# Second on-chip key/value projection per turn, with a later loop start, wider staging buffers and a single product buffer

A Trainium2 kernel in raw Bass, reviewed for correctness before it was run.

## The reference

~~~python
import numpy as np
import jax
import jax.numpy as jnp
def _softmax(x, axis=-1):
    return jax.nn.softmax(x, axis=axis)
def _gelu(x):
    return jax.nn.gelu(x, approximate=True)
def _silu(x):
    return jax.nn.silu(x)
def _sigmoid(x):
    return jax.nn.sigmoid(x)
def _layernorm(x, axis=-1, eps=1e-05):
    m = jnp.mean(x, axis=axis, keepdims=True)
    v = jnp.var(x, axis=axis, keepdims=True)
    return (x - m) / jnp.sqrt(v + eps)
def _scatter_add(tgt, idx, src, axis=0):
    return tgt.at[idx].add(src)
def _segment_sum(src, seg, n):
    return jax.ops.segment_sum(src, seg, n)
kernel_name = 'mk_gnn_resnorm_d1_gnn_r8_697fc6'
def setup_inputs(seed: int=0):
    np.random.seed(seed)
    _w = jnp.asarray
    def _rec_inputs():
        import jax
        import jax.numpy as jnp
        _gk = jax.random.key(seed)
        x = -0.0003713 + 1 * jax.random.normal(jax.random.fold_in(_gk, 1), (6250, 256), jnp.float32)
        src = jax.random.randint(jax.random.fold_in(_gk, 2), (100000,), 0, 6250, jnp.int32)
        dst = jax.random.randint(jax.random.fold_in(_gk, 3), (100000,), 0, 6250, jnp.int32)
        _o = jnp.argsort(dst, stable=True)
        src = src[_o]
        dst = dst[_o]
        return (x, src, dst)
    x, src, dst = _rec_inputs()
    def _L0_gnn_setup():
        import jax, jax.numpy as jnp
        import numpy as np
        import math
        N_NODES = 6250
        N_EDGES = 200000
        C = 256
        H = 8
        HD = C // H
        def _layernorm(x, g, b, eps=1e-05):
            mu = jnp.mean(x, axis=-1, keepdims=True)
            var = jnp.mean(jnp.square(x - mu), axis=-1, keepdims=True)
            return (x - mu) * jax.lax.rsqrt(var + eps) * g + b
        key = jax.random.key(seed)
        ks = jax.random.split(key, 16)
        s = 0.02
        d = {'feat': jax.random.normal(ks[0], (N_NODES, C), jnp.float32), 'edge_src': jax.random.randint(ks[1], (N_EDGES,), 0, N_NODES), 'edge_dst': jax.random.randint(ks[2], (N_EDGES,), 0, N_NODES), 'Wq': jax.random.normal(ks[3], (C, C), jnp.float32) * s, 'bq': jnp.zeros((C,), jnp.float32), 'Wk': jax.random.normal(ks[4], (C, C), jnp.float32) * s, 'bk': jnp.zeros((C,), jnp.float32), 'Wv': jax.random.normal(ks[5], (C, C), jnp.float32) * s, 'bv': jnp.zeros((C,), jnp.float32), 'Wp': jax.random.normal(ks[6], (C, C), jnp.float32) * s, 'bp': jnp.zeros((C,), jnp.float32), 'ln_g': jnp.ones((C,), jnp.float32), 'ln_b': jnp.zeros((C,), jnp.float32), 'W1': jax.random.normal(ks[7], (4 * C, C), jnp.float32) * s, 'b1': jnp.zeros((4 * C,), jnp.float32), 'W2': jax.random.normal(ks[8], (C, 4 * C), jnp.float32) * s, 'b2': jnp.zeros((C,), jnp.float32)}
        return d
    _L0_gnn_all = _L0_gnn_setup()
    _L0_gnn_in = {k: v for k, v in _L0_gnn_all.items() if k in ('Wq', 'bq', 'Wk', 'bk', 'Wv', 'bv', 'Wp', 'bp', 'ln_g', 'ln_b', 'W1', 'b1', 'W2', 'b2')}
    del _L0_gnn_all
    return {'x': x, 'src': src, 'dst': dst, 'L0_gnn_Wq': _L0_gnn_in['Wq'], 'L0_gnn_bq': _L0_gnn_in['bq'], 'L0_gnn_Wk': _L0_gnn_in['Wk'], 'L0_gnn_bk': _L0_gnn_in['bk'], 'L0_gnn_Wv': _L0_gnn_in['Wv'], 'L0_gnn_bv': _L0_gnn_in['bv'], 'L0_gnn_Wp': _L0_gnn_in['Wp'], 'L0_gnn_bp': _L0_gnn_in['bp'], 'L0_gnn_ln_g': _L0_gnn_in['ln_g'], 'L0_gnn_ln_b': _L0_gnn_in['ln_b'], 'L0_gnn_W1': _L0_gnn_in['W1'], 'L0_gnn_b1': _L0_gnn_in['b1'], 'L0_gnn_W2': _L0_gnn_in['W2'], 'L0_gnn_b2': _L0_gnn_in['b2']}
def reference(x, src, dst, L0_gnn_Wq, L0_gnn_bq, L0_gnn_Wk, L0_gnn_bk, L0_gnn_Wv, L0_gnn_bv, L0_gnn_Wp, L0_gnn_bp, L0_gnn_ln_g, L0_gnn_ln_b, L0_gnn_W1, L0_gnn_b1, L0_gnn_W2, L0_gnn_b2):
    import jax
    import jax.numpy as jnp
    def _L0_gnn_ref(feat, edge_src, edge_dst, Wq, bq, Wk, bk, Wv, bv, Wp, bp, ln_g, ln_b, W1, b1, W2, b2):
        import jax, jax.numpy as jnp
        import numpy as np
        import math
        N_NODES = 6250
        N_EDGES = 200000
        C = 256
        H = 8
        HD = C // H
        def _layernorm(x, g, b, eps=1e-05):
            mu = jnp.mean(x, axis=-1, keepdims=True)
            var = jnp.mean(jnp.square(x - mu), axis=-1, keepdims=True)
            return (x - mu) * jax.lax.rsqrt(var + eps) * g + b
        n = feat.shape[0]
        q = (feat @ Wq.T + bq).reshape(n, H, HD)
        k = (feat @ Wk.T + bk).reshape(n, H, HD)
        v = (feat @ Wv.T + bv).reshape(n, H, HD)
        score = jnp.einsum('ehd,ehd->eh', q[edge_dst], k[edge_src])
        score = jnp.clip(score / math.sqrt(HD), -10.0, 10.0)
        smax = jax.ops.segment_max(score, edge_dst, num_segments=n)
        smax = jnp.where(jnp.isfinite(smax), smax, 0.0)
        ex = jnp.exp(score - smax[edge_dst])
        den = jax.ops.segment_sum(ex, edge_dst, num_segments=n)
        alpha = ex / den[edge_dst]
        wv = jax.ops.segment_sum(alpha[:, :, None] * v[edge_src], edge_dst, num_segments=n).reshape(n, C)
        y = wv @ Wp.T + bp
        x = feat + y
        h = _layernorm(x, ln_g, ln_b)
        h = jax.nn.gelu(h @ W1.T + b1, approximate=False) @ W2.T + b2
        return x + h
    x = _layernorm(x + _L0_gnn_ref(x, src, dst, L0_gnn_Wq, L0_gnn_bq, L0_gnn_Wk, L0_gnn_bk, L0_gnn_Wv, L0_gnn_bv, L0_gnn_Wp, L0_gnn_bp, L0_gnn_ln_g, L0_gnn_ln_b, L0_gnn_W1, L0_gnn_b1, L0_gnn_W2, L0_gnn_b2), axis=-1)
    return x
_drawn_inputs = setup_inputs
def setup_inputs(seed=0):
    import zlib
    import numpy as np
    out = dict(_drawn_inputs(seed))
    spreads = {'L0_gnn_bq': (0.0, 0.8),
     'L0_gnn_bk': (0.0, 0.8),
     'L0_gnn_bv': (0.0, 0.504),
     'L0_gnn_bp': (0.0, 0.1),
     'L0_gnn_ln_g': (1.0, 0.6),
     'L0_gnn_ln_b': (0.0, 0.8),
     'L0_gnn_b1': (0.0, 0.485),
     'L0_gnn_b2': (0.0, 0.1)}
    factors = {'L0_gnn_Wq': 8.0, 'L0_gnn_Wk': 8.0, 'L0_gnn_Wv': 4.196, 'L0_gnn_Wp': 2.694}
    for name, (base, spread) in spreads.items():
        noise = np.random.default_rng([zlib.crc32(name.encode()), seed]).standard_normal(out[name].shape)
        drawn = base * np.exp(spread * noise) if base else spread * noise
        out[name] = jnp.asarray(drawn.astype(out[name].dtype))
    for name, factor in factors.items():
        out[name] = (out[name] * factor).astype(out[name].dtype)
    return out
~~~

## The kernel before

This version passed the check below.

Parts that the change does not touch are left out, as marked.

~~~python
import concourse.bass as bass
from concourse import mybir
from contextlib import ExitStack
P = 128
C, H = 256, 8
HD = C // H
HIDDEN = 4 * C
KC = C // P
FC = HIDDEN // P
ACC = C + H
KVW = 2 * C + H
TILES = 4
SLOTS = 8
HALF_TURN = SLOTS // 2
HALF = 16
WIN = 32
WINDOW_STARTS = (0, 10, 25, 41)
PAIR_TILES = 2 * TILES
STORE_ROWS = 80
FIRST_OUT = WIN
CLIP = 10.0
SCALE = float(HD) ** -0.5
EPS = 1e-5
ROOT_SHARE = float(C) ** -0.5
ROOT_STEPS = 3 + 3 + 5 + 1
NORM_STEPS = 2 + ROOT_STEPS
ROOT_MAGIC = float(0x5F3759DF)
NO_NODE = 1 << 20
SB = 2 * P
X_SLOTS = 9
ST_SLOTS = 4
EARLY_Q = 2
CHECK_FROM = 3
CHECK_STEPS = 13
BIAS_SPLIT = (14, 16, 18)
X_TILE = TILES - 1
X_FIRST = 3
X_ODD = 7
X_SLOT = 7
EX_COL = 0
IOTA_COL = 2 * TILES * H
GENERAL_STEPS = 15 + FC + 2 * NORM_STEPS
def configure(nodes, edges):
    global NODES, EDGES, BATCHES, PAIRS, TURNS, HALVES, EDGE_COLS, FULL_TILES, REST
    global UNITS, ROWS, SUPERBLOCKS, FIRST_ROWS, WINDOWS, CHECKED, Q_UNITS, Q_CHECKED, LAST_TILES
    global KV_HALVES, LOOPED, LOOP_FROM, X_TURN, X_TILES, X_EARLY
    NODES, EDGES = nodes, edges
    HALVES = -(-edges // (P * HALF))
    BATCHES = HALVES * HALF // TILES
    PAIRS = BATCHES // 2
    TURNS = -(-(BATCHES + 3) // SLOTS)
    LOOPED = max(TURNS - 7, 0) // 2
    LOOP_FROM = 6 if LOOPED else TURNS - 1
    X_TURN = 2 if LOOPED else TURNS
    X_EARLY = X_FIRST + X_ODD
    X_TILES = [(0, 0, 3), (0, 1, 2), (0, 1, 3)]
    X_TILES += [divmod(2 * p + 5, SLOTS) + (X_TILE,) for p in range(X_ODD)]
    X_TILES += [(turn, X_SLOT, X_TILE) for turn in range(TURNS) if x_turn(turn)]
    EDGE_COLS = BATCHES * TILES
    FULL_TILES, REST = divmod(edges, P)
    UNITS = max(-(-(nodes + STORE_ROWS) // SB), EARLY_Q)
    Q_UNITS = EARLY_Q + TURNS - 1
    Q_CHECKED = (PAIRS - 2) // 4
    ROWS = UNITS * SB
    KV_HALVES = sum(kv_halves(u) for u in range(UNITS))
    SUPERBLOCKS = -(-nodes // SB)
    FIRST_ROWS = nodes - (SUPERBLOCKS - 1) * SB
    WINDOWS = -(-nodes // P)
    CHECKED = PAIRS // 4
    LAST_TILES = FULL_TILES - (PAIRS - 1) * PAIR_TILES
def kv_halves(u):
    return 1 if u * SB + P >= NODES else 2
def x_turn(turn):
    return not isinstance(turn, int) or X_TURN <= turn < LOOP_FROM + 2 * LOOPED
def x_early(turn, i):
    p = 4 * turn + i // 2 if isinstance(turn, int) else X_ODD
    return X_FIRST + p if p < X_ODD else None
def x_tiles(turn, i):
    if not isinstance(turn, int):
        return (X_TILE,) if i == X_SLOT else ()
    return tuple(t for u, b, t in X_TILES if (u, b) == (turn, i))
def x_index(turn, i):
    if not isinstance(turn, int):
        return turn + (x_index(LOOP_FROM, i) - LOOP_FROM)
    return max(k for k, (u, b, t) in enumerate(X_TILES) if (u, b) == (turn, i))
def kv_done(turn, i):
    if isinstance(turn, int):
        return sum(16 * (TILES - len(x_tiles(u, i))) for u in range(turn + 1))
    each = 16 * (TILES - len(x_tiles(turn, i)))
    return turn * each + (kv_done(LOOP_FROM, i) - LOOP_FROM * each)
configure(6250, 100000)
def gnn_program(nc, xT, x, x_src, w_qkvT, b_kv, wpT, b_rows, ln_gb, w1T, b1, w2T, edge_src, edge_dst, edge_dstT,
                bases, out):
    f32, f32r, i32 = mybir.dt.float32, mybir.dt.float32r, mybir.dt.int32
    ALU, ACT, AX = mybir.AluOpType, mybir.ActivationFunctionType, mybir.AxisListType
    kv_dram = nc.dram_tensor("kv_rows", [KV_HALVES * P, 2 * C], f32).ap()
    q_dram = nc.dram_tensor("q_rows", [Q_UNITS * SB, 2 * C], f32r).ap()
    q_rows_dram = q_dram.bitcast(f32)
    agg_dram = nc.dram_tensor("agg_rows", [ROWS, ACC], f32).ap()
    ctx, early = ExitStack(), ExitStack()
    with ctx:
        def sb(name, shape, dt=f32, stack=ctx):
            return stack.enter_context(nc.sbuf_tensor(name, shape, dt))
        def sem(name):
            return ctx.enter_context(nc.semaphore(name))
# ... lines 106 to 124 left out
        bases_sb = sb("bases_sb", [P, PAIRS + 1], i32)
        dloc = sb("dloc", [P, EDGE_COLS])
        carry_all = sb("carry_all", [P, PAIRS])
        margins = sb("margins", [P, 6])
        least = sb("least", [1, 4])
        xg = sb("xg", [P, max(len(X_TILES) - X_EARLY, 1), C])
        xgT = sb("xgT", [P, KC, P])
        x_src_sb = sb("x_src_sb", [P, len(X_TILES)], i32)
        src_sb = sb("src_sb", [P, 4, HALF], i32)
        dst_rows = sb("dst_rows", [P, 2, HALF_TURN * P], i32)
        distance = sb("distance", [P, 2 * P])
        onehotT = sb("onehotT", [P, 4, 2 * P], f32r)
        idle_rows = sb("idle_rows", [P, 2, TILES])
        onehot = sb("onehot", [P, 4, PAIR_TILES, WIN])
        qwin = sb("qwin", [P, 4, 2, C], f32r)
        acc_sb = sb("acc_sb", [P, 2, ACC])
        base_rise = acc_sb[:, 0, 0:PAIRS]
# ... lines 142 to 172 left out
        bkv_sb = sb("bkv_sb", [P, 2 * C], f32, early)
        xT_sb = sb("xT_sb", [P, X_SLOTS, KC, SB], f32, early)
        xT_parts = sb("xT_parts", [P, 2, 2, KC, SB], f32r, early)
        kv_out = sb("kv_out", [P, ST_SLOTS, 2, 2 * C], f32, early)
        early.close()
        kv = sb("kv", [P, SLOTS, TILES, KVW])
        prod = sb("prod", [P, 2, TILES * C])
        staged = sb("staged", [P, 2, ACC])
        clipped = sb("clipped", [P, 2, TILES * H])
        score = sb("score", [P, 2, TILES * H])
        quad = ctx.enter_context(nc.psum_tensor("quad", [P, 4, 512], f32))
        bank4 = ctx.enter_context(nc.psum_tensor("bank4", [P, 512], f32))
        bank5 = ctx.enter_context(nc.psum_tensor("bank5", [P, 512], f32))
        bank6 = ctx.enter_context(nc.psum_tensor("bank6", [P, 512], f32))
        bank7 = ctx.enter_context(nc.psum_tensor("bank7", [P, 512], f32))
# ... lines 188 to 483 left out
        def _(sp):
# ... lines 485 to 540 left out
            def load_next_rows(turn, t):
                sp.wait_ge(s_ohT, 4 * turn + 2 * t + 2)
                sp.sem_inc(s_gate_sp, 1)
                load_destination_rows(turn + 1, t)
# ... lines 545 to 654 left out
            def general():
                sp.sem_inc(g_turn, 1)
                def window(w):
                    sp.wait_ge(g_turn, w * (HALVES * HALF) + 1)
                    sp.sem_inc(s_gate_sp, 1)
                    sp.dma_start(row_parts(qwin[:, 0]), q_rows_dram[bass.ds(w * P, P), :]).then_inc(g_q, 16)
                def group(n, g):
                    sp.wait_ge(g_turn, n * HALF + 1)
                    sp.sem_inc(s_gate_sp, 1)
                    sp.dma_start(src_sb[:, 0], edge_src[:, bass.ds(g * HALF, HALF)]).then_inc(g_src, 16)
                    sp.dma_start(g_dst_sb[:], edge_dst[:, bass.ds(g * HALF, HALF)]).then_inc(g_dst, 16)
                def store(w):
                    sp.wait_ge(g_turn, (w + 1) * (HALVES * HALF) + 1)
                    sp.sem_inc(s_gate_sp, 1)
                    sp.dma_start(agg_dram[bass.ds(w * P, P), :], acc_sb[:, 0]).then_inc(g_st, 16)
                    sp.wait_ge(g_st, 16 * (w + 1))
                    sp.sem_inc(s_gate_sp, 1)
# ... lines 672 to 685 left out
        def _(pool):
            nc.gpsimd.memset(ident[:], 0.0).then_inc(s_ident, 1)
            nc.gpsimd.memset(agg_in[:], 0.0).then_inc(s_const, 1)
            nc.gpsimd.memset(x_in[:], 0.0).then_inc(s_const, 1)
            nc.gpsimd.iota(iota_row[:], [[1, P]], base=0, channel_multiplier=0,
                           allow_small_or_imprecise_dtypes=True).then_inc(s_const, 1)
            nc.gpsimd.iota(iota_col[:], [[0, 1]], base=0, channel_multiplier=1,
                           allow_small_or_imprecise_dtypes=True).then_inc(s_const, 1)
            nc.gpsimd.memset(one_col[:], 1.0).then_inc(s_const, 1)
            nc.gpsimd.iota(node_ends[:], [[SB, CHECKED]], base=FIRST_ROWS, channel_multiplier=0,
                           allow_small_or_imprecise_dtypes=True).then_inc(s_const, 1)
            nc.gpsimd.iota(q_ends[:], [[SB, Q_CHECKED]], base=EARLY_Q * SB - STORE_ROWS, channel_multiplier=0,
                           allow_small_or_imprecise_dtypes=True).then_inc(s_const, 1)
            pool.wait_ge(s_const, 7)
            for i in range(TILES):
                if i:
                    pool.wait_ge(s_placer, i)
                nc.gpsimd.iota(place_row[WIN * i:WIN * (i + 1), :], [[0, 1]], base=WINDOW_STARTS[i],
                               channel_multiplier=1, allow_small_or_imprecise_dtypes=True).then_inc(s_placer, 1)
            nc.gpsimd.memset(one_rows[:].bitcast(f32), 1.0).then_inc(s_const, 1)
            pool.wait_ge(s_ident, 1)
            pool.wait_ge(s_placer, TILES)
            nc.gpsimd.affine_select(out=ident[:], in_=ident[:], compare_op=ALU.not_equal, fill=1.0,
                                    base=0, pattern=[[-1, P]], channel_multiplier=1).then_inc(s_const, 1)
            pool.wait_ge(s_xsrc, 16)
            for k in range(len(X_TILES)):
                pool.wait_ge(s_mm, min(4 + 14 * k // 9, KV_HALVES))
                nc.gpsimd.indirect_dma_start(
                    out=x_rows(k), out_offset=None, in_=x,
                    in_offset=bass.IndirectOffsetOnAxis(ap=x_src_sb[:, k:k + 1], axis=0))\
                    .then_inc(s_xe if k < X_EARLY else s_xg, 16)
            pool.wait_ge(s_chk, 8)
            pool.wait_ge(s_lo, 16)
            for t in range(min(ST_SLOTS, UNITS)):
                pool.wait_ge(s_kvst[t], 16 * (-(-(UNITS - t) // ST_SLOTS)))
            def pause(parity, t, last):
                done = nc.gpsimd.memset(idle_rows[:, parity, t:t + 1], 0.0)
                if last:
                    done.then_inc(s_pause, 1)
            def edges(turn, r, parity):
                for i in range(SLOTS):
# ... lines 727 to 730 left out
                    if i % 4 == 0:
                        pool.wait_ge(s_src[buffer], 16 * (r + 1))
                    if exists(n - SLOTS, BATCHES):
                        pool.wait_ge(s_part, n - SLOTS + 1)
                        pool.sem_inc(s_gate_pool, 1)
                    if exists(n - 2, BATCHES):
                        pool.wait_ge(s_pause, n - 1)
                        pool.sem_inc(s_gate_pool, 1)
                    tiles = gathered(n) - len(x_tiles(turn, i))
                    for t in range(tiles):
                        col = (i % 4) * TILES + t
                        gather_rows(kv[:, i, t, 0:2 * C], src_sb[:, buffer, col:col + 1]).then_inc(s_kv[i], 16)
                        pause(i % 2, t, t == tiles - 1)
            turns(pool, edges)
            def general():
                def group(n, g):
                    pool.wait_ge(g_src, 16 * (n + 1))
                def tile(m, n, i):
                    pool.wait_ge(g_turn, m + 1)
                    pool.sem_inc(s_gate_pool, 1)
                    gather_rows(kv[:, 0, 0, 0:2 * C], src_sb[:, 0, i:i + 1]).then_inc(g_kv[i], 16)
                general_tiles(pool, group_start=group, tile=tile)
            on_general(pool, general)
        @block.tensor
        def _(pe):
# ... lines 756 to 774 left out
            for u in range(UNITS):
                if u:
                    pe.wait_ge(s_xlo, u + 1)
                for a in range(kv_halves(u)):
# ... lines 779 to 781 left out
                    if n == 0:
                        first_rows(quad[:, 0, :]).then_inc(s_mm, 1)
                        continue
                    split_matmul(quad[:, n % 4, :], [(
                        [xT_parts[:, u % 2, part, k, a * P:(a + 1) * P] for part in range(2)],
                        [wkv_sb[:, part, k] for part in range(2)],
                    ) for k in range(KC)]).then_inc(s_mm, 1)
            def early_units():
                pe.wait_ge(s_w[KC], 16)
# ... lines 791 to 803 left out
                for e in range(EARLY_Q):
                    pe.wait_ge(s_qb, e + 1)
                    subtract_rounded(quad[:, (KV_HALVES + e) % 4], early_q[e]).then_inc(s_qm, 1)
            def merge(p, slot):
                pe.wait_ge(s_stc, p + 1)
# ... lines 809 to 811 left out
            def q_rows(n, slot, p, uses):
                pe.wait_ge(s_qwin[slot // 2], 64 * uses)
                pe.wait_ge(s_ohT, p + 1)
                if exists(n - 1, BATCHES):
                    pe.wait_ge(s_prod, n)
# ... lines 817 to 833 left out
            def project_q(turn):
# ... lines 835 to 842 left out
                last.then_inc(f_qm, 1)
            def transpose_x(k, rows, bank=bank7, col=0):
                for j in range(KC):
                    last = nc.tensor.transpose(bank[:, col + j * P:col + (j + 1) * P], rows[:, j * P:(j + 1) * P], ident[:])
                last.then_inc(s_xgT, 1)
            def project_x(k, columns, bank=bank7):
                pe.wait_ge(s_xgTc, k + 1)
                bias_matmul(bank[:], BKV)
                for j in range(KC):
# ... lines 852 to 854 left out
            def first_x_tiles():
                pe.wait_ge(s_xe, 16 * X_EARLY)
                transpose_x(0, x_rows(0), bank7, 0)
                transpose_x(1, x_rows(1), bank7, SB)
                transpose_x(2, x_rows(2), bank4, 0)
                project_x(0, hT[:, :, 0:P])
                pe.wait_ge(s_xgTc, X_FIRST)
                project_x(1, hT[:, :, P:SB], bank4)
                pe.wait_ge(s_qb, 2 * EARLY_Q)
                q_rows(0, 0, 0, 1)
                pe.wait_ge(s_xkv, 1)
                project_x(2, xgT)
            def transpose_wv(s):
                pe.wait_ge(f_wv, s + 1)
                if exists(s + 1, Q_UNITS - EARLY_Q):
                    pe.wait_ge(f_qb, 2 * s + 4)
                if exists(s - 2, SUPERBLOCKS):
                    pe.wait_ge(f_z, s - 1)
# ... lines 873 to 915 left out
            def last_ffn1(s, pair, bank):
                pe.wait_ge(f_hT, s + 1)
                ffn1_pair(pair, quad[:, bank]).then_inc(f_f1, 1)
            def node_steps(turn, i):
                ends = isinstance(turn, int) and turn == TURNS - 1
                if i <= 3 and exists(turn - 2, SUPERBLOCKS):
                    ffn1(turn - 2, i)
                early_x = x_early(turn, i)
                if early_x and i % 2 == 0:
                    pe.wait_ge(s_xkv, early_x)
                    transpose_x(early_x, x_rows(early_x))
                if early_x and i % 2 == 1:
                    project_x(early_x, xgT)
                if i + 3 == X_SLOT and x_turn(turn):
                    if exists(turn - 2, SUPERBLOCKS):
                        pe.wait_ge(f_ev, 4 * (turn - 1))
                    k = x_index(turn, X_SLOT)
                    pe.wait_ge(s_xrow, k - X_EARLY + 1)
                    transpose_x(k, distance)
                if i + 2 == X_SLOT and x_turn(turn):
                    project_x(x_index(turn, X_SLOT), xgT)
                if i == 1 and exists(turn, Q_UNITS - EARLY_Q):
                    project_q(turn)
                if i == 2 and exists(turn, Q_UNITS - EARLY_Q):
                    pe.wait_ge(f_qb, 2 * turn + 1)
                    subtract_rounded(bank6, q_next).then_inc(f_qm, 1)
                if i == 3 and exists(turn - 1, SUPERBLOCKS):
# ... lines 943 to 951 left out
            pe.wait_ge(s_place, 2)
            pe.wait_ge(s_kvb, KV_HALVES)
            pe.wait_ge(s_chk, 8)
            nc.tensor.transpose(bank6[0:1, 0:P], margins[:, 4:5], ident[:]).then_inc(s_chkT, 1)
            pe.wait_ge(s_iota, 1)
            first_x_tiles()
# ... lines 958 to 960 left out
            pe.wait_ge(f_gelu, s - 1)
            pe.wait_ge(s_prod, BATCHES)
            ffn2_part(range(FC), quad[:, 1]).then_inc(f_f2, 1)
            pe.wait_ge(f_wv, s + 1)
            pe.wait_ge(s_accc, PAIRS)
            wv_transposes(bank4).then_inc(f_wvT, 1)
            transpose_h(s - 1)
            pe.wait_ge(f_x2, s)
# ... lines 969 to 976 left out
            pe.wait_ge(f_tail, FC)
            ffn2_part(range(FC // 2, FC), bank4).then_inc(f_f2, 1)
            pe.wait_ge(f_hn, s + 1)
            h_transposes().then_inc(f_hTp, 1)
            for pair in range(4):
                last_ffn1(s, pair, (2, 3, 0, 1)[pair])
            pe.wait_ge(s_ev, BATCHES)
            pe.wait_ge(f_x2, s + 1)
            for a, bank in enumerate((bank5, bank6)):
# ... lines 986 to 990 left out
                    done = nc.tensor.matmul(rows, hid[:, f, a * P:(a + 1) * P], w2_sb[:, f * C:(f + 1) * C],
                                            start=False, stop=(f == FC - 1))
                done.then_inc(f_f2, 1)
            def general():
                def tile(m, n, i):
                    pe.wait_ge(g_oh, m + 1)
                    nc.tensor.transpose(bank4[:, 0:P], distance[:, 0:P], ident[:]).then_inc(g_ohT, 1)
                    pe.wait_ge(g_ohTc, m + 1)
                    nc.tensor.matmul(quad[:, 0, 0:C], onehotT[:, 0, 0:P], qwin[:, 0, 0], start=True, stop=False)
                    nc.tensor.matmul(quad[:, 0, 0:C], onehotT[:, 0, 0:P], qwin[:, 0, 1], start=False, stop=True)\
                        .then_inc(g_qe, 1)
                    pe.wait_ge(g_ev, m + 1)
                    nc.tensor.matmul(bank5[:, 0:ACC], distance[:, 0:P], kv[:, 0, 0, C:KVW], start=True, stop=True)\
                        .then_inc(g_acc, 1)
                def window(w):
                    pe.wait_ge(g_q, 16 * (w + 1))
                    pe.sem_inc(s_gate_pe, 1)
                general_tiles(pe, window_start=window, tile=tile)
                def nodes(s):
# ... lines 1010 to 1025 left out
        def _(act):
            def x_high(u):
                act.wait_ge(s_x[u % X_SLOTS], 16 * (u // X_SLOTS + 1))
                if u >= 2:
                    act.wait_ge(s_mm, 2 * u - 2)
                nc.scalar.activation(xT_parts[:, u % 2, 0], xT_sb[:, u % X_SLOTS], ACT.Copy).then_inc(s_xhi, 1)
            def weight_high(t):
                act.wait_ge(s_w[t], 16)
                nc.scalar.activation(wkv_sb[:, 0, t], wqkv_in[:, t, C:3 * C], ACT.Copy).then_inc(s_whi, 1)
            weight_high(0)
            x_high(0)
            for t in range(1, KC):
                weight_high(t)
            for u in range(1, UNITS):
                x_high(u)
                for e in range(EARLY_Q):
                    if u == min(e + 2, UNITS - 1):
                        nc.scalar.activation(early_x[e], xT_sb[:, e], ACT.Copy).then_inc(s_xq, 1)
                if u == min(BIAS_SPLIT[0], UNITS - 1):
                    act.wait_ge(s_rows, 16 * 3)
                    nc.scalar.activation(bias_rows[0:1], bias_in[:], ACT.Copy).then_inc(s_bias, 1)
            def transposed_onehots(p, slot, uses):
                act.wait_ge(s_drow[slot // 2], 16 * uses)
                if exists(p - 1, PAIRS):
                    act.wait_ge(s_ohT, p)
                nc.scalar.activation(distance[:], dst_rows[:, slot // 2, slot % 2 * 2 * P:(slot % 2 + 1) * 2 * P],
                                     ACT.Abs, bias=minus_start[:, bass.ds(p, 1)]).then_inc(s_dist, 1)
                act.wait_ge(s_dist, p + 1)
                if exists(p - 4, PAIRS):
                    act.wait_ge(s_qe, 2 * p - 6)
                nc.scalar.activation(onehotT[:, slot], distance[:], ACT.Relu, scale=-1.0, bias=one_col[:])                    .then_inc(s_ohT, 1)
            def exponent(n, slot):
                act.wait_ge(s_clip, n + 1)
                if exists(n - 1, BATCHES):
                    act.wait_ge(s_ev, n)
                first = EX_COL + slot % 2 * TILES * H
                nc.scalar.activation(bank5[:, first:first + TILES * H], clipped[:, slot % 2], ACT.Exp, scale=SCALE)
                nc.scalar.activation(kv[:, slot, :, 2 * C:KVW],
                                     clipped[:, slot % 2].rearrange("p (i h) -> p i h", h=H),
                                     ACT.Exp, scale=SCALE).then_inc(s_exp, 1)
            def stage(p, slot):
                act.wait_ge(s_part, 2 * p + 2)
                if exists(p - 2, PAIRS):
                    act.wait_ge(s_mrg, p - 1)
                nc.scalar.activation(staged[:, slot % 2], bank4[:, 0:ACC], ACT.Copy).then_inc(s_stc, 1)
            def copy_sums(p, slot):
                act.wait_ge(s_mrg, p + 1)
                if exists(p - 2, PAIRS):
                    act.wait_ge(s_aggst, 16 * (p - 1))
                nc.scalar.activation(acc_sb[:, slot % 2], bank4[:, 0:ACC], ACT.Copy).then_inc(s_accc, 1)
            def select_carry(p, slot):
                nc.scalar.activation(place[:, slot % 2, 0:1], carry_all[:, bass.ds(p, 1)], ACT.Copy).then_inc(s_csel, 1)
            def copy_q(turn):
                act.wait_ge(f_qm, 2 * turn + 1)
                if exists(turn - 1, Q_UNITS - EARLY_Q):
                    act.wait_ge(f_qst, 16 * turn)
                nc.scalar.activation(q_next[:, :, 0], q_of(bank6[:]), ACT.Copy).then_inc(f_qb, 1)
            def copy_q_rest(turn):
                act.wait_ge(f_qm, 2 * turn + 2)
                nc.scalar.activation(q_next[:, :, 1], q_of(bank6[:]), ACT.Copy).then_inc(f_qb, 1)
            def copy_x_rows(turn):
                k = x_index(turn, X_SLOT)
                act.wait_ge(s_ohT, 4 * turn + 4)
                if isinstance(turn, int) and turn == X_TURN:
                    act.wait_ge(s_xg, 16 * (len(X_TILES) - X_EARLY))
                nc.scalar.activation(distance[:], xg[:, bass.ds(k - X_EARLY, 1), :].rearrange("p k n -> p (k n)"),
                                     ACT.Copy).then_inc(s_xrow, 1)
            def copy_x_columns(k):
                act.wait_ge(s_xgT, k + 1)
                act.wait_ge(s_xkvm, k)
                nc.scalar.activation(xgT[:].rearrange("p k n -> p (k n)"), bank7[:, 0:KC * P], ACT.Copy)\
                    .then_inc(s_xgTc, 1)
            def copy_x_kv(k, batch, tile, bank=bank7):
                turn, i = batch
                act.wait_ge(s_xkvm, k + 1)
                if exists(turn - 1, TURNS):
                    act.wait_ge(s_part, SLOTS * (turn - 1) + i + 1)
                nc.scalar.activation(kv[:, i, tile, 0:2 * C], bank[:], ACT.Copy).then_inc(s_xkv, 1)
            def first_x_tiles():
                act.wait_ge(s_xgT, 2)
                nc.scalar.activation(hT[:].rearrange("p k (a n) -> p a k n", n=P),
                                     bank7[:].rearrange("p (a k n) -> p a k n", k=KC, n=P), ACT.Copy).then_inc(s_xgTc, 2)
                act.wait_ge(s_xgT, 3)
                nc.scalar.activation(xgT[:].rearrange("p k n -> p (k n)"), bank4[:, 0:KC * P], ACT.Copy)\
                    .then_inc(s_xgTc, 1)
                act.wait_ge(s_chk, 8)
                act.wait_ge(s_lo, 16)
                for t in range(min(ST_SLOTS, UNITS)):
                    act.wait_ge(s_kvst[t], 16 * (-(-(UNITS - t) // ST_SLOTS)))
                for k, (turn, i, tile) in enumerate(X_TILES[0:X_FIRST]):
# ... lines 1116 to 1168 left out
            def last_gelus(s):
                act.wait_ge(f_f2, s)
                for f in range(FC):
                    act.wait_ge(f_f1, 4 * s + f // 2 + 1)
                    nc.scalar.activation(hid[:, f], quad[:, (2, 3, 0, 1)[f // 2], f % 2 * SB:(f % 2 + 1) * SB],
                                         ACT.Gelu, bias=b1_sb[:, f:f + 1]).then_inc(f_tail, 1)
            def node_steps(turn, i):
                ends = isinstance(turn, int) and turn == TURNS - 1
                early_x = x_early(turn, i)
                if early_x and i % 2 == 1:
                    copy_x_kv(early_x, X_TILES[early_x][0:2], X_TILE)
                if i + 1 == X_SLOT and x_turn(turn):
                    copy_x_kv(x_index(turn, X_SLOT), (turn, X_SLOT), X_TILE)
                if i == 2 and exists(turn, Q_UNITS - EARLY_Q):
                    copy_q(turn)
                if i == 3 and exists(turn, Q_UNITS - EARLY_Q):
                    copy_q_rest(turn)
                if i + 4 == X_SLOT and x_turn(turn):
                    copy_x_rows(turn)
                if early_x and i % 2 == 0:
                    copy_x_columns(early_x)
                if i + 3 == X_SLOT and x_turn(turn):
                    copy_x_columns(x_index(turn, X_SLOT))
                if i <= 3 and exists(turn - 2, SUPERBLOCKS):
                    ffn1_bias(turn - 2, i)
                if i == 3 and exists(turn - 1, SUPERBLOCKS):
                    copy_wv(turn - 1)
                if i == 4 and not ends and exists(turn - 2, SUPERBLOCKS):
                    gelu(turn - 2)
# ... lines 1198 to 1227 left out
            nc.scalar.activation(minus_ident[:], ident[:], ACT.Copy, scale=-1.0)
            act.wait_ge(s_kvb, KV_HALVES)
            for part in range(2):
                for e in range(EARLY_Q):
                    act.wait_ge(s_qm, EARLY_Q * part + e + 1)
                    nc.scalar.activation(early_q[e][:, :, part], q_of(quad[:, (KV_HALVES + e) % 4]), ACT.Copy)\
                        .then_inc(s_qb, 1)
            nc.scalar.activation(bank5[:, IOTA_COL:IOTA_COL + WIN], iota_row[:, 0:WIN], ACT.Copy).then_inc(s_iota, 1)
            act.wait_ge(s_start, 1)
            act.wait_ge(s_rise, 2)
# ... lines 1238 to 1244 left out
            act.wait_ge(f_y, s)
            copy_wvT(bank4).then_inc(f_wvTc, 1)
            scale_h(s - 1)
            last_gelus(s - 1)
# ... lines 1249 to 1257 left out
            def general():
                def tile(m, n, i):
                    act.wait_ge(g_ohT, m + 1)
                    nc.scalar.activation(onehotT[:, 0, 0:P], bank4[:, 0:P], ACT.Copy).then_inc(g_ohTc, 1)
                    act.wait_ge(g_clip, m + 1)
                    nc.scalar.activation(kv[:, 0, 0, 2 * C:KVW], clipped[:, 0, 0:H], ACT.Exp, scale=SCALE)\
# ... lines 1264 to 1280 left out
        def _(dve):
# ... lines 1282 to 1285 left out
            def add_biases(u):
                for a in range(kv_halves(u)):
                    n = 2 * u + a
                    dve.wait_ge(s_mm, n + 1)
                    if a == 0 and u >= ST_SLOTS:
                        dve.wait_ge(s_kvst[u % ST_SLOTS], 16 * (u // ST_SLOTS))
# ... lines 1292 to 1317 left out
            def check_step(k):
# ... lines 1319 to 1323 left out
                if k == 1:
# ... lines 1325 to 1329 left out
                    nc.vector.tensor_tensor(by_pair(dloc[:]), by_pair(dloc[:]),
                                            tile_start[:].rearrange("p h i -> p (h i)").unsqueeze(1)
                                            .broadcast_to([P, PAIRS, PAIR_TILES]), ALU.subtract).then_inc(s_dloc, 1)
                if k == 2:
                    nc.vector.tensor_scalar(minus_start[:], bases_sb[:, 0:PAIRS], place_row[:], -1.0,
                                            ALU.add, ALU.mult).then_inc(s_start, 1)
                    nc.vector.tensor_tensor(base_rise[:], bases_sb[:, 1:PAIRS + 1], bases_sb[:, 0:PAIRS],
                                            ALU.subtract).then_inc(s_rise, 1)
# ... lines 1338 to 1373 left out
            def set_flag():
# ... lines 1375 to 1380 left out
                nc.vector.tensor_tensor(slack[:, PAIRS + CHECKED:PAIRS + CHECKED + Q_CHECKED], q_ends[:],
                                        bases_sb[0:1, 5:PAIRS:4], ALU.subtract).then_inc(s_chk, 1)
                nc.vector.tensor_reduce(least[:, 0:1], bank6[0:1, 0:P], AX.X, ALU.min).then_inc(s_chk, 1)
                dve.wait_ge(s_chk, 10)
                nc.vector.tensor_reduce(least[:, 1:2], slack[:], AX.X, ALU.min).then_inc(s_chk, 1)
                dve.wait_ge(s_chk, 11)
                nc.vector.tensor_tensor(least[:, 2:3], least[:, 0:1], least[:, 1:2], ALU.min).then_inc(s_chk, 1)
                dve.wait_ge(s_chk, 12)
                nc.vector.tensor_scalar(general_flag[:], least[:, 2:3], 0.0, None, ALU.is_lt).then_inc(s_flag, 1)
# ... lines 1390 to 1420 left out
                                        ALU.is_equal)
            def products(n, slot, turn):
                dve.wait_ge(s_kv[slot], kv_done(turn, slot) - 16 * (TILES - gathered(n)))
                if x_tiles(turn, slot):
                    dve.wait_ge(s_xkv, x_index(turn, slot) + 1)
                dve.wait_ge(s_qe, n + 1)
                if exists(n - 2, BATCHES):
                    dve.wait_ge(s_score, n - 1)
                nc.vector.tensor_tensor(prod[:, slot % 2].rearrange("p (i c) -> p i c", c=C), kv[:, slot, :, 0:C],
                                        quad[:, :, 0:C], ALU.mult).then_inc(s_prod, 1)
            def scores(n, slot):
                dve.wait_ge(s_prod, n + 1)
                if exists(n - 2, BATCHES):
                    dve.wait_ge(s_clip, n - 1)
                nc.vector.tensor_reduce(score[:, slot % 2], prod[:, slot % 2].rearrange("p (h d) -> p h d", d=HD),
                                        AX.X, ALU.add).then_inc(s_score, 1)
            def clip(n, slot):
                dve.wait_ge(s_score, n + 1)
                if exists(n - 2, BATCHES):
                    dve.wait_ge(s_exp, n - 1)
                nc.vector.tensor_scalar(clipped[:, slot % 2], score[:, slot % 2], CLIP / SCALE, -CLIP / SCALE,
                                        ALU.min, ALU.max).then_inc(s_clip, 1)
            def weight(n, slot):
                dve.wait_ge(s_exp, n + 1)
                first = EX_COL + slot % 2 * TILES * H
                nc.vector.tensor_tensor(kv[:, slot, :, C:2 * C].rearrange("p i (h d) -> p i h d", d=HD),
                                        kv[:, slot, :, C:2 * C].rearrange("p i (h d) -> p i h d", d=HD),
                                        bank5[:, first:first + TILES * H].rearrange("p (i h) -> p i h", h=H)
                                        .unsqueeze(3).broadcast_to([P, TILES, H, HD]),
                                        ALU.mult).then_inc(s_ev, 1)
            def normalise(s):
                dve.wait_ge(f_agg, 16 * (s + 1))
# ... lines 1453 to 1559 left out
            def general():
# ... lines 1561 to 1572 left out
                def group(n, g):
                    dve.wait_ge(g_dst, 16 * (n + 1))
                    nc.vector.tensor_tensor(g_dloc[:], g_dst_sb[:], window_base[:].broadcast_to([P, HALF]),
                                            ALU.subtract).then_inc(g_loc, 1)
                    dve.wait_ge(g_loc, n + 1)
                def tile(m, n, i):
                    nc.vector.tensor_tensor(distance[:, 0:P], g_dloc[:, i:i + 1].broadcast_to([P, P]), iota_row[:],
                                            ALU.is_equal).then_inc(g_oh, 1)
                    dve.wait_ge(g_kv[i], 16 * (n + 1))
                    dve.wait_ge(g_qe, m + 1)
                    nc.vector.tensor_tensor(prod[:, 0, 0:C], kv[:, 0, 0, 0:C], quad[:, 0, 0:C], ALU.mult)\
                        .then_inc(g_prod, 1)
                    dve.wait_ge(g_prod, m + 1)
                    nc.vector.tensor_reduce(score[:, 0, 0:H], prod[:, 0, 0:C].rearrange("p (h d) -> p h d", d=HD),
                                            AX.X, ALU.add).then_inc(g_score, 1)
                    dve.wait_ge(g_score, m + 1)
                    nc.vector.tensor_scalar(clipped[:, 0, 0:H], score[:, 0, 0:H], CLIP / SCALE, -CLIP / SCALE,
                                            ALU.min, ALU.max).then_inc(g_clip, 1)
                    dve.wait_ge(g_exp, m + 1)
                    nc.vector.tensor_tensor(kv[:, 0, 0, C:2 * C].rearrange("p (h d) -> p h d", d=HD),
                                            kv[:, 0, 0, C:2 * C].rearrange("p (h d) -> p h d", d=HD),
                                            kv[:, 0, 0, 2 * C:KVW].unsqueeze(2).broadcast_to([P, H, HD]),
                                            ALU.mult).then_inc(g_ev, 1)
                    dve.wait_ge(g_acc, m + 1)
                    nc.vector.tensor_tensor(acc_sb[:, 0], acc_sb[:, 0], bank5[:, 0:ACC], ALU.add)\
# ... lines 1598 to 1630 left out
def kernel(**inputs):
# ... lines 1632 to 1665 left out
    for name, v in arrays.items():
        args.append(nc.dram_tensor(name, v.shape, mybir.dt.from_np(v.dtype), kind="ExternalInput").ap())
    args.append(nc.dram_tensor("out", (NODES, C), mybir.dt.float32, kind="ExternalOutput").ap())
# ... lines 1669 to 1672 left out
~~~

## The change

The change moves more key/value rows from the indirect gather to on-chip projection. From turn 13 to turn 23, each turn transposes and projects two gathered x tiles: one for slot 7 of this turn, and one for tile 3 of slot 1 in the next turn. `distance`, `xgT` and `xg` grow to hold the extra tile. The rolled loop now starts at turn 14, so its body is uniform, `prod` becomes a single buffer to give back space, and the early x gathers are paced more evenly over the key/value phase.

~~~diff
--- before.py
+++ after.py
@@ -36,27 +36,31 @@
 X_TILE = TILES - 1
 X_FIRST = 3
 X_ODD = 7
 X_SLOT = 7
+X_NEXT = 1
 EX_COL = 0
 IOTA_COL = 2 * TILES * H
 GENERAL_STEPS = 15 + FC + 2 * NORM_STEPS
 def configure(nodes, edges):
     global NODES, EDGES, BATCHES, PAIRS, TURNS, HALVES, EDGE_COLS, FULL_TILES, REST
     global UNITS, ROWS, SUPERBLOCKS, FIRST_ROWS, WINDOWS, CHECKED, Q_UNITS, Q_CHECKED, LAST_TILES
-    global KV_HALVES, LOOPED, LOOP_FROM, X_TURN, X_TILES, X_EARLY
+    global KV_HALVES, LOOPED, LOOP_FROM, X_TURN, X_NEXT_TURN, X_TILES, X_EARLY
     NODES, EDGES = nodes, edges
     HALVES = -(-edges // (P * HALF))
     BATCHES = HALVES * HALF // TILES
     PAIRS = BATCHES // 2
     TURNS = -(-(BATCHES + 3) // SLOTS)
-    LOOPED = max(TURNS - 7, 0) // 2
-    LOOP_FROM = 6 if LOOPED else TURNS - 1
+    LOOPED = max(TURNS - 15, 0) // 2
+    LOOP_FROM = 14 if LOOPED else TURNS - 1
     X_TURN = 2 if LOOPED else TURNS
+    X_NEXT_TURN = LOOP_FROM - 1 if LOOPED else TURNS
     X_EARLY = X_FIRST + X_ODD
     X_TILES = [(0, 0, 3), (0, 1, 2), (0, 1, 3)]
     X_TILES += [divmod(2 * p + 5, SLOTS) + (X_TILE,) for p in range(X_ODD)]
-    X_TILES += [(turn, X_SLOT, X_TILE) for turn in range(TURNS) if x_turn(turn)]
+    for turn in range(TURNS):
+        X_TILES += [(turn, X_SLOT, X_TILE)] if x_turn(turn) else []
+        X_TILES += [(turn + 1, X_NEXT, X_TILE)] if x_next_turn(turn) else []
     EDGE_COLS = BATCHES * TILES
     FULL_TILES, REST = divmod(edges, P)
     UNITS = max(-(-(nodes + STORE_ROWS) // SB), EARLY_Q)
     Q_UNITS = EARLY_Q + TURNS - 1
@@ -71,18 +75,20 @@
 def kv_halves(u):
     return 1 if u * SB + P >= NODES else 2
 def x_turn(turn):
     return not isinstance(turn, int) or X_TURN <= turn < LOOP_FROM + 2 * LOOPED
+def x_next_turn(turn):
+    return not isinstance(turn, int) or X_NEXT_TURN <= turn < LOOP_FROM + 2 * LOOPED
 def x_early(turn, i):
     p = 4 * turn + i // 2 if isinstance(turn, int) else X_ODD
     return X_FIRST + p if p < X_ODD else None
 def x_tiles(turn, i):
     if not isinstance(turn, int):
-        return (X_TILE,) if i == X_SLOT else ()
+        return (X_TILE,) if i in (X_SLOT, X_NEXT) else ()
     return tuple(t for u, b, t in X_TILES if (u, b) == (turn, i))
 def x_index(turn, i):
     if not isinstance(turn, int):
-        return turn + (x_index(LOOP_FROM, i) - LOOP_FROM)
+        return 2 * turn + (x_index(LOOP_FROM, i) - 2 * LOOP_FROM)
     return max(k for k, (u, b, t) in enumerate(X_TILES) if (u, b) == (turn, i))
 def kv_done(turn, i):
     if isinstance(turn, int):
         return sum(16 * (TILES - len(x_tiles(u, i))) for u in range(turn + 1))
@@ -127,13 +133,13 @@
         carry_all = sb("carry_all", [P, PAIRS])
         margins = sb("margins", [P, 6])
         least = sb("least", [1, 4])
         xg = sb("xg", [P, max(len(X_TILES) - X_EARLY, 1), C])
-        xgT = sb("xgT", [P, KC, P])
+        xgT = sb("xgT", [P, 2, KC, P])
         x_src_sb = sb("x_src_sb", [P, len(X_TILES)], i32)
         src_sb = sb("src_sb", [P, 4, HALF], i32)
         dst_rows = sb("dst_rows", [P, 2, HALF_TURN * P], i32)
-        distance = sb("distance", [P, 2 * P])
+        distance = sb("distance", [P, 2, SB])
         onehotT = sb("onehotT", [P, 4, 2 * P], f32r)
         idle_rows = sb("idle_rows", [P, 2, TILES])
         onehot = sb("onehot", [P, 4, PAIR_TILES, WIN])
         qwin = sb("qwin", [P, 4, 2, C], f32r)
@@ -175,9 +181,9 @@
         xT_parts = sb("xT_parts", [P, 2, 2, KC, SB], f32r, early)
         kv_out = sb("kv_out", [P, ST_SLOTS, 2, 2 * C], f32, early)
         early.close()
         kv = sb("kv", [P, SLOTS, TILES, KVW])
-        prod = sb("prod", [P, 2, TILES * C])
+        prod = sb("prod", [P, TILES * C])
         staged = sb("staged", [P, 2, ACC])
         clipped = sb("clipped", [P, 2, TILES * H])
         score = sb("score", [P, 2, TILES * H])
         quad = ctx.enter_context(nc.psum_tensor("quad", [P, 4, 512], f32))
@@ -708,9 +714,9 @@
             nc.gpsimd.affine_select(out=ident[:], in_=ident[:], compare_op=ALU.not_equal, fill=1.0,
                                     base=0, pattern=[[-1, P]], channel_multiplier=1).then_inc(s_const, 1)
             pool.wait_ge(s_xsrc, 16)
             for k in range(len(X_TILES)):
-                pool.wait_ge(s_mm, min(4 + 14 * k // 9, KV_HALVES))
+                pool.wait_ge(s_mm, min(3 + (KV_HALVES - 9) * k // len(X_TILES), KV_HALVES))
                 nc.gpsimd.indirect_dma_start(
                     out=x_rows(k), out_offset=None, in_=x,
                     in_offset=bass.IndirectOffsetOnAxis(ap=x_src_sb[:, k:k + 1], axis=0))\
                     .then_inc(s_xe if k < X_EARLY else s_xg, 16)
@@ -862,9 +868,9 @@
                 project_x(1, hT[:, :, P:SB], bank4)
                 pe.wait_ge(s_qb, 2 * EARLY_Q)
                 q_rows(0, 0, 0, 1)
                 pe.wait_ge(s_xkv, 1)
-                project_x(2, xgT)
+                project_x(2, xgT[:, 0])
             def transpose_wv(s):
                 pe.wait_ge(f_wv, s + 1)
                 if exists(s + 1, Q_UNITS - EARLY_Q):
                     pe.wait_ge(f_qb, 2 * s + 4)
@@ -924,17 +930,25 @@
                 if early_x and i % 2 == 0:
                     pe.wait_ge(s_xkv, early_x)
                     transpose_x(early_x, x_rows(early_x))
                 if early_x and i % 2 == 1:
-                    project_x(early_x, xgT)
+                    project_x(early_x, xgT[:, 0])
                 if i + 3 == X_SLOT and x_turn(turn):
                     if exists(turn - 2, SUPERBLOCKS):
                         pe.wait_ge(f_ev, 4 * (turn - 1))
                     k = x_index(turn, X_SLOT)
-                    pe.wait_ge(s_xrow, k - X_EARLY + 1)
-                    transpose_x(k, distance)
+                    pe.wait_ge(s_xrow, turn - X_TURN + 1)
+                    transpose_x(k, distance[:, 0])
+                    if x_next_turn(turn):
+                        transpose_x(k + 1, distance[:, 1], bank7, SB)
                 if i + 2 == X_SLOT and x_turn(turn):
-                    project_x(x_index(turn, X_SLOT), xgT)
+                    project_x(x_index(turn, X_SLOT), xgT[:, 0])
+                if i + 1 == X_SLOT and x_next_turn(turn):
+                    k = x_index(turn, X_SLOT)
+                    pe.wait_ge(s_xkv, k + 1)
+                    project_x(k + 1, xgT[:, 1])
+                if i == X_SLOT and x_next_turn(turn):
+                    pe.wait_ge(s_xkv, x_index(turn, X_SLOT) + 2)
                 if i == 1 and exists(turn, Q_UNITS - EARLY_Q):
                     project_q(turn)
                 if i == 2 and exists(turn, Q_UNITS - EARLY_Q):
                     pe.wait_ge(f_qb, 2 * turn + 1)
@@ -993,15 +1007,15 @@
                 done.then_inc(f_f2, 1)
             def general():
                 def tile(m, n, i):
                     pe.wait_ge(g_oh, m + 1)
-                    nc.tensor.transpose(bank4[:, 0:P], distance[:, 0:P], ident[:]).then_inc(g_ohT, 1)
+                    nc.tensor.transpose(bank4[:, 0:P], distance[:, 0, 0:P], ident[:]).then_inc(g_ohT, 1)
                     pe.wait_ge(g_ohTc, m + 1)
                     nc.tensor.matmul(quad[:, 0, 0:C], onehotT[:, 0, 0:P], qwin[:, 0, 0], start=True, stop=False)
                     nc.tensor.matmul(quad[:, 0, 0:C], onehotT[:, 0, 0:P], qwin[:, 0, 1], start=False, stop=True)\
                         .then_inc(g_qe, 1)
                     pe.wait_ge(g_ev, m + 1)
-                    nc.tensor.matmul(bank5[:, 0:ACC], distance[:, 0:P], kv[:, 0, 0, C:KVW], start=True, stop=True)\
+                    nc.tensor.matmul(bank5[:, 0:ACC], distance[:, 0, 0:P], kv[:, 0, 0, C:KVW], start=True, stop=True)\
                         .then_inc(g_acc, 1)
                 def window(w):
                     pe.wait_ge(g_q, 16 * (w + 1))
                     pe.sem_inc(s_gate_pe, 1)
@@ -1047,14 +1061,14 @@
             def transposed_onehots(p, slot, uses):
                 act.wait_ge(s_drow[slot // 2], 16 * uses)
                 if exists(p - 1, PAIRS):
                     act.wait_ge(s_ohT, p)
-                nc.scalar.activation(distance[:], dst_rows[:, slot // 2, slot % 2 * 2 * P:(slot % 2 + 1) * 2 * P],
+                nc.scalar.activation(distance[:, 0], dst_rows[:, slot // 2, slot % 2 * 2 * P:(slot % 2 + 1) * 2 * P],
                                      ACT.Abs, bias=minus_start[:, bass.ds(p, 1)]).then_inc(s_dist, 1)
                 act.wait_ge(s_dist, p + 1)
                 if exists(p - 4, PAIRS):
                     act.wait_ge(s_qe, 2 * p - 6)
-                nc.scalar.activation(onehotT[:, slot], distance[:], ACT.Relu, scale=-1.0, bias=one_col[:])                    .then_inc(s_ohT, 1)
+                nc.scalar.activation(onehotT[:, slot], distance[:, 0], ACT.Relu, scale=-1.0, bias=one_col[:])                    .then_inc(s_ohT, 1)
             def exponent(n, slot):
                 act.wait_ge(s_clip, n + 1)
                 if exists(n - 1, BATCHES):
                     act.wait_ge(s_ev, n)
@@ -1087,15 +1101,16 @@
                 k = x_index(turn, X_SLOT)
                 act.wait_ge(s_ohT, 4 * turn + 4)
                 if isinstance(turn, int) and turn == X_TURN:
                     act.wait_ge(s_xg, 16 * (len(X_TILES) - X_EARLY))
-                nc.scalar.activation(distance[:], xg[:, bass.ds(k - X_EARLY, 1), :].rearrange("p k n -> p (k n)"),
-                                     ACT.Copy).then_inc(s_xrow, 1)
-            def copy_x_columns(k):
-                act.wait_ge(s_xgT, k + 1)
+                rows = 2 if x_next_turn(turn) else 1
+                nc.scalar.activation(distance[:, 0:rows], xg[:, bass.ds(k - X_EARLY, rows), :], ACT.Copy)\
+                    .then_inc(s_xrow, 1)
+            def copy_x_columns(k, tiles=1):
+                act.wait_ge(s_xgT, k + tiles)
                 act.wait_ge(s_xkvm, k)
-                nc.scalar.activation(xgT[:].rearrange("p k n -> p (k n)"), bank7[:, 0:KC * P], ACT.Copy)\
-                    .then_inc(s_xgTc, 1)
+                nc.scalar.activation(xgT[:, 0:tiles].rearrange("p i k n -> p (i k n)"), bank7[:, 0:tiles * SB], ACT.Copy)\
+                    .then_inc(s_xgTc, tiles)
             def copy_x_kv(k, batch, tile, bank=bank7):
                 turn, i = batch
                 act.wait_ge(s_xkvm, k + 1)
                 if exists(turn - 1, TURNS):
@@ -1105,9 +1120,9 @@
                 act.wait_ge(s_xgT, 2)
                 nc.scalar.activation(hT[:].rearrange("p k (a n) -> p a k n", n=P),
                                      bank7[:].rearrange("p (a k n) -> p a k n", k=KC, n=P), ACT.Copy).then_inc(s_xgTc, 2)
                 act.wait_ge(s_xgT, 3)
-                nc.scalar.activation(xgT[:].rearrange("p k n -> p (k n)"), bank4[:, 0:KC * P], ACT.Copy)\
+                nc.scalar.activation(xgT[:, 0].rearrange("p k n -> p (k n)"), bank4[:, 0:KC * P], ACT.Copy)\
                     .then_inc(s_xgTc, 1)
                 act.wait_ge(s_chk, 8)
                 act.wait_ge(s_lo, 16)
                 for t in range(min(ST_SLOTS, UNITS)):
@@ -1178,8 +1193,10 @@
                 if early_x and i % 2 == 1:
                     copy_x_kv(early_x, X_TILES[early_x][0:2], X_TILE)
                 if i + 1 == X_SLOT and x_turn(turn):
                     copy_x_kv(x_index(turn, X_SLOT), (turn, X_SLOT), X_TILE)
+                if i == X_SLOT and x_next_turn(turn):
+                    copy_x_kv(x_index(turn, X_SLOT) + 1, (turn + 1, X_NEXT), X_TILE)
                 if i == 2 and exists(turn, Q_UNITS - EARLY_Q):
                     copy_q(turn)
                 if i == 3 and exists(turn, Q_UNITS - EARLY_Q):
                     copy_q_rest(turn)
@@ -1187,9 +1204,9 @@
                     copy_x_rows(turn)
                 if early_x and i % 2 == 0:
                     copy_x_columns(early_x)
                 if i + 3 == X_SLOT and x_turn(turn):
-                    copy_x_columns(x_index(turn, X_SLOT))
+                    copy_x_columns(x_index(turn, X_SLOT), 2 if x_next_turn(turn) else 1)
                 if i <= 3 and exists(turn - 2, SUPERBLOCKS):
                     ffn1_bias(turn - 2, i)
                 if i == 3 and exists(turn - 1, SUPERBLOCKS):
                     copy_wv(turn - 1)
@@ -1423,17 +1440,17 @@
                 dve.wait_ge(s_kv[slot], kv_done(turn, slot) - 16 * (TILES - gathered(n)))
                 if x_tiles(turn, slot):
                     dve.wait_ge(s_xkv, x_index(turn, slot) + 1)
                 dve.wait_ge(s_qe, n + 1)
-                if exists(n - 2, BATCHES):
-                    dve.wait_ge(s_score, n - 1)
-                nc.vector.tensor_tensor(prod[:, slot % 2].rearrange("p (i c) -> p i c", c=C), kv[:, slot, :, 0:C],
+                if exists(n - 1, BATCHES):
+                    dve.wait_ge(s_score, n)
+                nc.vector.tensor_tensor(prod[:].rearrange("p (i c) -> p i c", c=C), kv[:, slot, :, 0:C],
                                         quad[:, :, 0:C], ALU.mult).then_inc(s_prod, 1)
             def scores(n, slot):
                 dve.wait_ge(s_prod, n + 1)
                 if exists(n - 2, BATCHES):
                     dve.wait_ge(s_clip, n - 1)
-                nc.vector.tensor_reduce(score[:, slot % 2], prod[:, slot % 2].rearrange("p (h d) -> p h d", d=HD),
+                nc.vector.tensor_reduce(score[:, slot % 2], prod[:].rearrange("p (h d) -> p h d", d=HD),
                                         AX.X, ALU.add).then_inc(s_score, 1)
             def clip(n, slot):
                 dve.wait_ge(s_score, n + 1)
                 if exists(n - 2, BATCHES):
@@ -1575,16 +1592,16 @@
                     nc.vector.tensor_tensor(g_dloc[:], g_dst_sb[:], window_base[:].broadcast_to([P, HALF]),
                                             ALU.subtract).then_inc(g_loc, 1)
                     dve.wait_ge(g_loc, n + 1)
                 def tile(m, n, i):
-                    nc.vector.tensor_tensor(distance[:, 0:P], g_dloc[:, i:i + 1].broadcast_to([P, P]), iota_row[:],
+                    nc.vector.tensor_tensor(distance[:, 0, 0:P], g_dloc[:, i:i + 1].broadcast_to([P, P]), iota_row[:],
                                             ALU.is_equal).then_inc(g_oh, 1)
                     dve.wait_ge(g_kv[i], 16 * (n + 1))
                     dve.wait_ge(g_qe, m + 1)
-                    nc.vector.tensor_tensor(prod[:, 0, 0:C], kv[:, 0, 0, 0:C], quad[:, 0, 0:C], ALU.mult)\
+                    nc.vector.tensor_tensor(prod[:, 0:C], kv[:, 0, 0, 0:C], quad[:, 0, 0:C], ALU.mult)\
                         .then_inc(g_prod, 1)
                     dve.wait_ge(g_prod, m + 1)
-                    nc.vector.tensor_reduce(score[:, 0, 0:H], prod[:, 0, 0:C].rearrange("p (h d) -> p h d", d=HD),
+                    nc.vector.tensor_reduce(score[:, 0, 0:H], prod[:, 0:C].rearrange("p (h d) -> p h d", d=HD),
                                             AX.X, ALU.add).then_inc(g_score, 1)
                     dve.wait_ge(g_score, m + 1)
                     nc.vector.tensor_scalar(clipped[:, 0, 0:H], score[:, 0, 0:H], CLIP / SCALE, -CLIP / SCALE,
                                             ALU.min, ALU.max).then_inc(g_clip, 1)
~~~

## The check

The check is the build for the chip, then a run in the instruction-level simulator with its race detector on. The run must end, and the outputs must be finite and agree with the reference within bounds. The ways it can end:

A. it passes
B. a data race: two accesses to the same memory (SBUF, PSUM or DRAM) that nothing orders, a PSUM bank conflict among them
C. a semaphore race: a wait that different increments can meet, or an increment or clear that is not ordered with a wait and can change what the wait sees
D. deadlock or hang: instructions wait on each other for ever, whether the build finds the cycle, the simulator stops, or the run times out
E. NaN or inf turns up in an output or on the way
F. wrong values: finite, but they differ from the reference by more than the check allows
G. a read of memory that was never written or still holds another tile's data, or an access out of bounds
H. the build refuses the kernel: no space, an operand or instruction that the hardware rules do not allow, or a check of the builder such as low-precision accumulation
I. the chip stops the program with an error

## The review, before the run

**Counts.** With 6250 nodes and 100000 edges there are 196 batches and 25 turns. `LOOPED` is 5, `LOOP_FROM` is 14 and the loop covers turns 14 to 23. `X_NEXT_TURN` is 13.
- `X_TILES` holds 10 early tiles, 11 single turns (2 to 12) and 11 double turns (13 to 23), 43 in all, so `xg` has 33 rows.
- `x_index(13,7)=21`, `(14,1)=22`, `(14,7)=23`, `(23,7)=41`, `(24,1)=42`. The symbolic form `2 * turn + (23 - 28)` gives 23, 25, and so on; slot 1 gives 22, 24. Both match.
- The last read `bass.ds(k - X_EARLY, 2)` starts at 31 and ends at 33, in bounds.
- Batch 193 (turn 24, slot 1) covers tiles 769, 771, 773 and 775, all below `FULL_TILES` = 781.

**Gather counts.** `x_tiles(13,1)` is empty, so Pool still gathers four tiles there. From turn 14 slot 1 gathers three. `kv_done(turn, 1)` is linear over the loop and anchored at 14, so `s_kv[1]` agrees.

**kv slot 1, tile 3.** ACT writes it at step (t,7) after `act.wait_ge(s_part, SLOTS * (turn - 1) + i + 1)`, which is 8t+2, so batch 8t+1 has been consumed. DVE reads it after `s_xkv >= x_index + 1`. `s_xkv` rises in k order: k at step 6, k+1 at step 7. Safe.

**bank7.**
- Both transposes follow the `f_ev` wait and fill columns 0–255 and 256–511.
- ACT reads all 512 columns after `s_xgT >= k + 2`.
- `project_x(k)` waits `s_xgTc >= k+1`; the count jumps from k to k+2, as `first_x_tiles` already does.
- The second projection waits `s_xkv >= k+1`, so the first result has left the bank.
- The next FFN use is covered by the new `pe.wait_ge(s_xkv, x_index(turn, X_SLOT) + 2)` at step 7. It is needed, because the slot 7 products no longer imply the last copy.

**xgT and distance.** `act.wait_ge(s_xkvm, k)` covers the projection that read `xgT[:, 1]` a turn earlier. `distance[:, 1]` is rewritten only after ACT has passed `s_xgT >= k+2`. One-hot work touches only `distance[:, 0]`, in the old order. `s_xrow` rises once per turn, and `turn - X_TURN + 1` matches that.

**Deadlock.** PE now waits at steps 6 and 7 for an ACT copy of the same step. Step 2 has a visible precedent: `subtract_rounded` waits `f_qb` from `copy_q`. `transpose_wv` likewise waits `f_qb` 2s+4, which is ACT's step-3 copy if it is called at step 3 with s = turn-1. ACT's own waits (`s_xkvm`, and `s_part` at 8t and 8t+2) refer to PE work already issued.

**Single prod.** `products(n)` now waits `s_score >= n`, and `scores(n)` still waits `s_prod`. This is right if DVE issues `scores(n-1)` before `products(n)`. That is the natural order, since PE refills `quad` only after `s_prod`. The opposite order would hang on the first steps, and the driving loop is not shown.

**Aliasing and space.** `kv` and part of `prod` sit over the freed early buffers. ACT and Pool wait for `s_chk`, `s_lo` and all `s_kvst` before the late phase, and DVE follows through `s_kv`. The grown buffers `xg`, `xgT` and `distance` add about 13 KiB per partition, and the late region shrinks by 4 KiB. The Trainium skill's SBUF page gives about 208 KiB usable on trn2. The total cannot be summed from what is shown.

**Pacing.** `s_mm` thresholds now run from 3 to 42 of 49, so they are reachable. They start earlier than before, which matters only if an early `x_rows` buffer has another user.

**Shapes and numerics.** `distance[:, 0]`, `xgT[:, 0]` and the general path are indexed consistently. The arithmetic is the same projection already used for single tiles.

Least trusted: the unseen DVE order around the single `prod`, then the SBUF total.

A 80%, B 5%, C 2%, D 6%, E 0.5%, F 2%, G 1%, H 3%, I 0.5%

Forecast: A

## The result

The version passed the check. It also gave the right result on a Trainium2 chip.

## Which parts matter

Each of these was run through the same check:

- the change without its part at lines 135 to 928 (from `distance = sb("distance", [P, 2 * P])`) of the kernel before: was refused by the build ("AssertionError: matmul output partition dimension mismatch: expected 256 (lhsT free dimension), but got 128 /   line 760, in gnn_program: @block.tensor /   line 971, in _: first_x_tiles()")
- the change without its part at lines 933 to 1051 (from `pe.wait_ge(s_xrow, k - X_EARLY + 1)`) of the kernel before: was refused by the build ("IndexError: slice (Some(0), Some(128), None) for dimension 1 is out of range [0, 2] for [128, 2, 256] /   line 322, in turns: body(turn, turn // 2, turn % 2) /   line 917, in edges: node_steps(turn, i)")
- the change without its part at lines 1056 to 1182 (from `nc.scalar.activation(onehotT[:, slot], distance[:], ACT.Relu, scale=-1`) of the kernel before: was refused by the build ("AssertionError: activation free size mismatch: AP[0] has 256 elements per partition, AP[1] has 512 elements per partition /   line 1683, in kernel: gnn_program(nc, *args) /   line 1039, in gnn_program: @block.scalar")

## Why

The version passed the check and gave the right result on a Trainium2 chip. The visible lines support this place by place.

**Counts.** With 6250 nodes and 100000 edges, `TURNS` is 25, `LOOPED` is 5 and `LOOP_FROM` is 14, so the loop covers turns 14 to 23. `X_TILES` holds 10 early entries, 11 from turns 2 to 12, and 22 from turns 13 to 23, which makes 43. The paired read `bass.ds(k - X_EARLY, rows)` reaches row 33 of 33 at turn 23.

`X_NEXT_TURN = LOOP_FROM - 1` makes turn 14 the first turn whose slot 1 tile comes from the new next-turn projection, beside its own slot 7 tile, so the symbolic forms have a valid anchor. `return 2 * turn + (x_index(LOOP_FROM, i) - 2 * LOOP_FROM)` gives 23 for slot 7 and 22 for slot 1 at turn 14, and rises by two per turn. The old slope of one would pick wrong rows and wait values from turn 15 on (not run).

**`s_xrow`.** One copy now moves two rows but increments once. `pe.wait_ge(s_xrow, turn - X_TURN + 1)` counts turns to match. The old `k - X_EARLY + 1` would ask for 14 at turn 14, where ACT has made 13 increments. PE would wait there before its transposes. ACT later comes to `copy_x_columns` of the same turn, which needs those transposes through `s_xgT`, and the 14th increment lies after that in ACT's order. That would hang (not run).

**bank7.** Both transposes fill it, and ACT reads all of it after `act.wait_ge(s_xgT, k + tiles)`. `project_x` overwrites it after `s_xgTc`. The second projection waits `pe.wait_ge(s_xkv, k + 1)`, so the first result has been copied out. `pe.wait_ge(s_xkv, x_index(turn, X_SLOT) + 2)` at step 7 holds later PE work until the second result is out. Dropping the first wait would remove the visible order between the second projection's write and ACT's read of the first result (not run). The next PE write to the bank that the second wait holds back, an FFN use, is not shown; the visible transposes of the next turn also wait for `s_xrow`.

**Tile 3 of slot 1.** `act.wait_ge(s_part, SLOTS * (turn - 1) + i + 1)` becomes 8t+2 for the next-turn tile, so batch 8t+1 is finished with the slot. DVE waits `s_xkv` for `x_index(turn, slot) + 1`. At (24, 1) that is 43, the total number of increments. Pool gathers one tile fewer there, and `kv_done` uses the same `x_tiles`.

**Single `prod`.** `dve.wait_ge(s_score, n)` orders the next product behind the reduction that reads the buffer. The old `n - 1` by itself allowed one product ahead, which needs a second buffer (not run). The new wait cannot hang if `scores(n-1)` precedes `products(n)` on DVE. The driving loop is left out, but the run ended.

**Pacing.** `KV_HALVES` is 49 and the last threshold is 42, so no threshold is above the total.

**Shapes.** All three runs with a part left out were refused by the build. Unsliced `xgT` gave "expected 256 (lhsT free dimension), but got 128". Old PE indexing of `distance` gave an IndexError on `[128, 2, 256]`. Old ACT indexing gave 256 against 512 elements. They show that the new layouts and their users must change together.

**Not settled.** Each of those runs stopped in the build, so none tests a semaphore. Whether each new wait is necessary, whether the general path ran, how much SBUF is left, and whether the version is faster are not shown.

## On a chip

The version gave the right result on a Trainium2 chip, so for that run nothing about the values is left open; its speed is not shown. In general a simulator pass leaves real engine timing untested. The Trainium skill's PSUM page says that two engines in one bank and quadrant at once raise an error and can return wrong data, and in the code the waits on `s_xgT`, `s_xgTc`, `s_xkvm` and `s_xkv` are among what keeps PE and ACT apart on bank7.

## The review in hindsight

The forecast was right. The deciding step was to work the counts out with numbers (43 tiles, 33 rows, index 42 at (24, 1)) and then follow bank7 through both transposes, both projections and both copies.

The doubt about the single `prod` was placed fairly. The issue order of `products` and `scores` depends on a loop that is left out, and the review named the condition under which the new wait would hang.

One claim went further than the text. Of the step-7 wait on `s_xkv` the review says "It is needed, because the slot 7 products no longer imply the last copy." The next FFN use of bank7 is not visible, and no run removed that wait alone. The lines show that the wait is sufficient to order the copy before later PE work; that it is necessary remains an inference.

## What to carry to other kernels

When one instruction starts to carry two items, recount every semaphore on its path: a wait on a semaphore that still rises once per instruction must now count turns and others items, as `s_xrow` and `s_xgT` do here. When a rolled loop gains work that spills into the next trip, check that the loop starts late enough for its first trip to have the same shape as the rest, and check the symbolic index at the first and last trip. When a buffer gains a dimension, follow every user, since the three runs with a part left out were each refused over a mismatched shape or index. When two buffers become one, tighten the reuse wait by one and check the issue order that this wait now depends on.
